# A change to a kernel

A Trainium2 kernel in raw Bass for eight cores. Each change is traced through the code before it is run; then its result is given, and at the end why.

## The inputs

From the reference program:

~~~python
kernel_name = 'mk_seq_preln_d1_jaxref_1024_e26363'
def setup_inputs(seed: int = 0):
    np.random.seed(seed)
    _w = jnp.asarray
    def _L0_attn_setup():
        import math
        import jax, jax.numpy as jnp
        import numpy as np
        D_MODEL = 1024
        N_HEADS = 16
        HEAD_DIM = D_MODEL // N_HEADS
        B, L = (2, 2048)
        EPS = 1e-05
        def _gammas():
            return jnp.array([1.0 - 2.0 ** (-5 - math.floor(8 * i / N_HEADS)) for i in range(N_HEADS)], dtype=jnp.float32)
        def _decay_mask(seq_len):
            idx = jnp.arange(seq_len)
            diff = idx[:, None] - idx[None, :]
            g = _gammas()[:, None, None]
            pow_ = g ** jnp.maximum(diff, 0).astype(jnp.float32)
            return jnp.where(diff >= 0, pow_, 0.0)
        key = jax.random.key(seed)
        ks = jax.random.split(key, 7)
        s = 1.0 / math.sqrt(D_MODEL)
        x = jax.random.normal(ks[0], (B, L, D_MODEL), dtype=jnp.float32)
        Wq = jax.random.normal(ks[1], (N_HEADS, D_MODEL, HEAD_DIM), dtype=jnp.float32) * s
        Wk = jax.random.normal(ks[2], (N_HEADS, D_MODEL, HEAD_DIM), dtype=jnp.float32) * s
        Wv = jax.random.normal(ks[3], (N_HEADS, D_MODEL, HEAD_DIM), dtype=jnp.float32) * s
        gn_weight = jnp.ones((D_MODEL,), dtype=jnp.float32)
        gn_bias = jnp.zeros((D_MODEL,), dtype=jnp.float32)
        Wout = jax.random.normal(ks[4], (D_MODEL, D_MODEL), dtype=jnp.float32) * s
        return {'x': x, 'Wq': Wq, 'Wk': Wk, 'Wv': Wv, 'gn_weight': gn_weight, 'gn_bias': gn_bias, 'Wout': Wout}
    _L0_attn_in = _L0_attn_setup()
    def _L0_ffn_setup():
        import jax, jax.numpy as jnp
        import numpy as np
        B, S, H = (2, 4096, 1024)
        E, K, I = (8, 2, 1408)
        key = jax.random.key(seed)
        ks = jax.random.split(key, 9)
        sc = 0.02
        return {'hidden_states': jax.random.normal(ks[0], (B, S, H), jnp.float32), 'gate_w': jax.random.normal(ks[1], (E, H), jnp.float32) * sc, 'w_gate': jax.random.normal(ks[2], (E, H, I), jnp.float32) * sc, 'w_up': jax.random.normal(ks[3], (E, H, I), jnp.float32) * sc, 'w_down': jax.random.normal(ks[4], (E, I, H), jnp.float32) * sc, 'sw_gate': jax.random.normal(ks[5], (H, I), jnp.float32) * sc, 'sw_up': jax.random.normal(ks[6], (H, I), jnp.float32) * sc, 'sw_down': jax.random.normal(ks[7], (I, H), jnp.float32) * sc, 'shared_gate_w': jax.random.normal(ks[8], (1, H), jnp.float32) * sc}
    _L0_ffn_in = _L0_ffn_setup()
    _d = {
        "L0_attn_x": _L0_attn_in["x"],
        "L0_attn_Wq": _L0_attn_in["Wq"],
        "L0_attn_Wk": _L0_attn_in["Wk"],
        "L0_attn_Wv": _L0_attn_in["Wv"],
        "L0_attn_gn_weight": _L0_attn_in["gn_weight"],
        "L0_attn_gn_bias": _L0_attn_in["gn_bias"],
        "L0_attn_Wout": _L0_attn_in["Wout"],
        "L0_ffn_gate_w": _L0_ffn_in["gate_w"],
        "L0_ffn_w_gate": _L0_ffn_in["w_gate"],
        "L0_ffn_w_up": _L0_ffn_in["w_up"],
        "L0_ffn_w_down": _L0_ffn_in["w_down"],
        "L0_ffn_sw_gate": _L0_ffn_in["sw_gate"],
        "L0_ffn_sw_up": _L0_ffn_in["sw_up"],
        "L0_ffn_sw_down": _L0_ffn_in["sw_down"],
        "L0_ffn_shared_gate_w": _L0_ffn_in["shared_gate_w"],
    }
    _x0 = _d["L0_attn_x"]
    _d["L0_attn_x"] = jax.random.normal(jax.random.fold_in(jax.random.key(seed), 1), (8, 4096, 1024), dtype=_x0.dtype)
    del _x0
    return _d
~~~

## The kernel

This version passes the check below. Parts that the changes do not touch are left out, as marked.

~~~python
import math
import contextlib
import numpy as np
import ml_dtypes
import concourse.bass as bass
import concourse.mybir as mybir
from concourse.bass_utils import run_bass_kernel_spmd
F32 = mybir.dt.float32
BF16 = mybir.dt.bfloat16
I32 = mybir.dt.int32
U32 = mybir.dt.uint32
AF = mybir.ActivationFunctionType
ALU = mybir.AluOpType
AX = mybir.AxisListType
L, D, NH, HE = 4096, 1024, 16, 64
C = 128
SC = 512
NSC = L // SC
NCC = SC // C
IFF = 1408
NIT = IFF // 128
NTILE = L // SC
EPS = 1e-5
ENGINES = ("tensor", "vector", "scalar", "sync", "gpsimd")
ROW = D + 32
RT = 256
REG = L + RT
WSLOT = 8 * IFF
def _gammas64():
    return np.array([1.0 - 2.0 ** (-5 - math.floor(8 * i / NH)) for i in range(NH)],
                    dtype=np.float64)
class Sem:
    def __init__(self, nc, es, name):
        self.h = es.enter_context(nc.semaphore(name))
        self.n = 0
    def up(self, k=1):
        self.n += k
        return self.h, self.n
# ... lines 39 to 51 left out
def build_nc():
# ... lines 53 to 61 left out
    wd_h = nc.dram_tensor("wd", [8, IFF, D], F32, kind="ExternalInput")
    swg_h = nc.dram_tensor("swg", [D, IFF], F32, kind="ExternalInput")
    swu_h = nc.dram_tensor("swu", [D, IFF], F32, kind="ExternalInput")
    swd_h = nc.dram_tensor("swd", [IFF, D], F32, kind="ExternalInput")
    gnwb_h = nc.dram_tensor("gnwb", [C, 16], F32, kind="ExternalInput").ap()
    qsc_h = nc.dram_tensor("qsc", [C, 8 * C], F32, kind="ExternalInput").ap()
# ... lines 68 to 73 stand in the diff
    pad_h = nc.dram_tensor("pad", [RT, ROW // 2], F32, kind="ExternalInput").ap()
    out_h = nc.dram_tensor("out", [L + RT, D], F32, kind="ExternalOutput").ap()
    combT_h = nc.dram_tensor("combT_d", [NSC, C, 8 * SC], BF16, kind="Internal").ap()
    xs_h = nc.dram_tensor("xs", [8 * REG, ROW // 2], F32, kind="Internal").ap()
    es = contextlib.ExitStack()
    sb = lambda name, shape, dt: es.enter_context(nc.sbuf_tensor(name, shape, dt))
    wout_bf = sb("wout_bf", [C, 8 * D], BF16)
# ... lines 81 to 99 stand in the diff
def rsqrt_newton(v, ve, sh, y, a, b):
    v.drain()
    v.tensor_scalar(sh.bitcast(I32), ve.bitcast(I32), 1, None, ALU.logical_shift_right)
    v.drain()
    v.tensor_scalar(y.bitcast(I32), sh.bitcast(I32), -1.0, float(0x5f3759df), ALU.mult, ALU.add)
# ... lines 105 to 107 left out
        v.drain()
        v.tensor_tensor(b, a, ve, ALU.mult)
        v.drain()
        v.scalar_tensor_tensor(y, b, 1.5, y, ALU.add, ALU.mult)
        v.drain()
# ... lines 113 to 119 stand in the diff
    bank4 = lambda i: bank(i).rearrange("p (a b) -> p a b", a=4)
    qsc = sb1("qsc_sb", [C, 8, C], F32)
    ksc = sb1("ksc_sb", [C, 8, C], F32)
    gct = sb1("gct_sb", [C, 8, HE], F32)
# ... lines 124 to 131 stand in the diff
    vt = [sb1("vt%d" % i, [C, 4, D], BF16) for i in range(2)]
    ktok = [sb1("ktok%d" % i, [C, 4, D], BF16) for i in range(2)]
# ... lines 134 to 140 stand in the diff
    gst = sb1("gst", [C, 8, NSC, 6], F32)
    gmv = sb1("gmv", [C, 8, 2], F32)
    gs = sb1("gs", [C, 2, 8], F32)
    gw = sb1("gw", [C, 6, 8], F32)
# ... lines 145 to 156 stand in the diff
        for dst, k in ((mask, "mask"), (hones, "hones"), (gnwb, "gnwb")):
            s.dma_start(out=dst[:, :], in_=dr[k]).then_inc(cl.h, 16)
    wcol = dict(q=0, k=8 * D, v=16 * D)
    wtok = {}
    for kind, s_ in zip("kvq", gl):
        wtok[kind] = s_.up(16)
    t_wout = gl[3].up(32)
    def load_weights(g):
        for kind, s_ in zip("kvq", gl):
# ... lines 166 to 173 left out
    def load_x(c, after):
        def f(s):
            wait(s, after)
            for tt in range(4):
                s.dma_start(out=x_sb[:, tt, :],
                            in_=dr["x"][c * SC + tt * C:c * SC + (tt + 1) * C, :]
                            ).then_inc(xl.h, 16)
        em("sync", f)
        return xl.up(64)
    def stats(tts, loaded):
        def f(v):
            wait(v, loaded)
            for tt in tts:
                for k in range(2):
                    v.bn_stats(bst[:, tt, k, :], x_sb[:, tt, k * 512:(k + 1) * 512])
        em("vector", f)
    def rstd():
        def f(v):
            v.drain()
            for tt in range(4):
                v.bn_aggr(mv[:, tt, :], bst[:, tt, :, :])
            v.drain()
            v.tensor_scalar_add(nw[:, 0, :], mv[:, :, 1], EPS)
            rsqrt_newton(v, *(nw[:, k, :] for k in range(5)))
            v.scalar_tensor_tensor(nw[:, 5, :], mv[:, :, 0], -1.0, nw[:, 2, :], ALU.mult,
                                   ALU.mult).then_inc(v_n.h, 1)
        em("vector", f)
        return v_n.up()
    def normalise(rstd_tok, rows_free):
        toks = []
        for tt in range(4):
            def f(a, tt=tt):
                if tt == 0:
                    wait(a, rstd_tok)
                    wait(a, rows_free)
                a.activation(xln[:, tt, :], x_sb[:, tt, :], AF.Identity,
                             scale=nw[:, 2, tt:tt + 1], bias=nw[:, 5, tt:tt + 1]
                             ).then_inc(a_n.h, 1)
# ... lines 212 to 217 stand in the diff
            for tt in range(4):
                wait(s, toks[tt])
                s.dma_start_transpose(out=xlnT[c % 2][:, :, tt * C:(tt + 1) * C],
                                      in_=xln[:, tt, :]).then_inc(tx.h, 16)
        em("sync", f)
        return tx.up(64)
# ... lines 224 to 228 left out
    gfree = [None, None]
    ready = {}
    qkv_done = {}
    def qkv(c, gi, xt_tok):
        kind, idx = groups[gi]
        bk, free = gi % 2, gfree[gi % 2]
        par = c % 2
        def pe(q):
            if gi == 0:
                wait(q, xt_tok)
            if c == 0:
                wait(q, wtok[kind])
            wait(q, free)
# ... lines 242 to 251 left out
            i.then_inc(p_g.h, 1)
        em("tensor", pe)
        done = p_g.up()
        if kind == "v":
            def ev(a):
                wait(a, done)
                a.copy(vt[par][:, idx // 2, (idx % 2) * 512:(idx % 2 + 1) * 512], bank(bk)
                       ).then_inc(a_v.h, 1)
            em("scalar", ev)
            gfree[bk] = a_v.up()
        else:
            dst, tab = (qT, qsc) if kind == "q" else (kT, ksc)
            def ev(v):
                wait(v, done)
                v.tensor_tensor(dst[par][:, idx, :].rearrange("p (a b) -> p a b", a=4), bank4(bk),
                                tab[:, idx, :].unsqueeze(1).to_broadcast([C, 4, C]), ALU.mult
                                ).then_inc(v_e.h, 1)
            em("vector", ev)
            gfree[bk] = v_e.up()
            if kind == "k":
                tok = gfree[bk]
                def tr(s):
                    wait(s, tok)
                    s.dma_start_transpose(out=ktok[par][:, :, idx * C:(idx + 1) * C],
                                          in_=kT[par][:, idx, :]).then_inc(tk.h, 16)
                em("sync", tr)
                ready[(c, "ktok")] = tk.up(16)
# ... lines 279 to 285 stand in the diff
            return
        par = c % 2
        need = [ready[(c, "ktok")], ready[(c, "v", 2 * x)], ready[(c, "v", 2 * x + 1)], st["s_add"]]
        def pe(q):
            for t in need:
                wait(q, t)
            for i in range(8):
                r = q.matmul(bank4(6 + i // 4)[:, i % 4, :], ktok[par][:, x, i * C:(i + 1) * C],
                             vt[par][:, x, i * C:(i + 1) * C], start=True, stop=True)
            r.then_inc(p_u.h, 1)
        em("tensor", pe)
        done, cast = p_u.up(), st["s_cast"]
        t_add, t_mul = v_s.up(), v_s.up()
        def ve(v):
            wait(v, done)
# ... lines 301 to 308 left out
            v.tensor_mul(S32[:, :, :], S32[:, :, :], gct[:, :, :]).then_inc(v_s.h, 1)
        em("vector", ve)
        st["s_add"] = t_add
        def ac(a):
# ... lines 313 to 333 stand in the diff
        done = p_sc.up()
# ... lines 335 to 346 stand in the diff
        need = [masked, s_ready, st["o_free"][h], ready[(c, "v", 2 * x)], ready[(c, "v", 2 * x + 1)]]
        def pe(q):
            for t in need:
# ... lines 350 to 356 stand in the diff
                    i = q.matmul(bank4(4 + h)[r, j, :],
                                 vt[par][:, x, i_ * C + hf * HE:i_ * C + (hf + 1) * HE],
                                 am[h][:, hf, j, :], start=False, stop=True)
            i.then_inc(p_o.h, 1)
        em("tensor", pe)
        done = p_o.up()
        busy = [spill_tok.get(c - 2), gn_tok.get(c - 2)] if x == 0 and h == 0 else []
        def ac(a):
            for t in busy:
                wait(a, t)
            wait(a, done)
            a.copy(cb[par][:, 4 * h:4 * h + 4, x * C:(x + 1) * C], bank4(4 + h)
                   ).then_inc(a_o.h, 1)
        em("scalar", ac)
        st["o_free"][h] = a_o.up()
    def gn_stats(c, i0, i1):
        done = (a_o.h, 8 * (c + 1))
        def f(v):
            wait(v, done)
            for i in range(i0, i1):
                r = v.bn_stats(gst[:, i, c, :], cb[c % 2][:, i, :])
            r.then_inc(v_gs.h, 1)
        em("vector", f)
        gn_tok[c] = v_gs.up()
    def spill(c):
        done = (a_o.h, 8 * (c + 1))
        def f(s):
            wait(s, done)
            s.dma_start(out=dr["combT"][c], in_=cb[c % 2][:, :, :].rearrange("p a b -> p (a b)")
                        ).then_inc(sp.h, 16)
        em("sync", f)
# ... lines 388 to 419 stand in the diff
            update_state(c, x)
            m0 = scores(c, x, 0)
            g(b, b + 1)
            outputs(c, x, 0, m0, s_ready)
            m1 = scores(c, x, 1)
# ... lines 425 to 428 left out
            if c > 0:
                gn_stats(c - 1, 2 * x, 2 * x + 2)
            g(b + 2, b + 3)
            outputs(c, x, 1, m1, s_ready)
            if ln and x == 2:
                toks = normalise(n_tok, xt[c + 1])
# ... lines 435 to 440 stand in the diff
            t_sh = shs.up(32)
            def load_shared(gp, done=qkv_done[NSC - 1]):
                wait(gp, done)
                for k, h_ in enumerate((dr["swg"], dr["swu"])):
                    gp.dma_start(out=w48[:, k * WSLOT:(k + 1) * WSLOT],
# ... lines 446 to 451 stand in the diff
        v.drain()
        for i in range(8):
            v.bn_aggr(gmv[:, i, :], gst[:, i, :, :])
        v.drain()
# ... lines 456 to 462 left out
    def gn_pe(q):
        wait(q, t_gs)
        q.matmul(bank(2)[:, 0:16], hones[:, :], gs[:, :, :].rearrange("p a b -> p (a b)"),
                 start=True, stop=True).then_inc(p_gn.h, 1)
    em("tensor", gn_pe)
    def gn_v2(v):
# ... lines 469 to 477 left out
        v.tensor_mul(s12[:, 0:8], gw[:, 2, :], gnwb[:, 0:8])
        v.drain()
        v.tensor_mul(gw[:, 5, :], gs[:, 0, :], s12[:, 0:8])
        v.drain()
        v.tensor_sub(s12[:, 8:16], gnwb[:, 8:16], gw[:, 5, :])
        v.drain()
# ... lines 484 to 491 stand in the diff
    fcst = sb2("fcst_sb", [C, 20], F32)
    iota8 = fcst[:, 0:8]
    ebase = fcst[:, 8:16]
    ptok = fcst[:, 16:20]
    tail = w01[:, 2 * WSLOT:2 * WSLOT + 2 * SC + 2 * C]
    tri = tail[:, 2 * SC:2 * SC + 2 * C]
    tbl = sb2("tbl", [C, 3, 8], I32)
# ... lines 499 to 505 stand in the diff
    cl = sem("f_comb")
    tx = [sem("f_tx0"), sem("f_tx1")]
    st = [sem("f_st0"), sem("f_st1")]
    sct = sem("f_sct")
    padw = [sem("f_pad%d" % e) for e in range(8)]
    p_w, p_gu, p_dn, p_rt, p_rk = (sem("f_" + k) for k in ("pw", "pgu", "pdn", "prt", "prk"))
    v_aff, v_w, v_h, v_dn, v_nw, v_lg, v_arg, v_m, v_rk, v_pos, v_cnt, v_pad = (
        sem("f_v" + k) for k in ("aff", "w", "h", "dn", "nw", "lg", "arg", "m", "rk", "pos", "cnt", "pad"))
    a_si, a_nm, a_ex = (sem("f_a" + k) for k in ("si", "nm", "ex"))
    t_ld = ld.up(32)
    def ld_const(s):
        s.dma_start(out=fcst[:, :], in_=dr["fcst"]).then_inc(ld.h, 16)
        s.dma_start(out=tri, in_=dr["tri"]).then_inc(ld.h, 16)
    em("sync", ld_const)
# ... lines 520 to 528 stand in the diff
        w_, row = ((dr["wg"], IFF), (dr["wu"], IFF), (dr["wd"], D))[k]
        g.dma_start(out=wslot[sl][:, b0 * row:b1 * row],
                    in_=bass.AP(w_, e * D * IFF + b0 * C * row,
                                [[row, C], [C * row, b1 - b0], [1, row]])).then_inc(wsem[sl].h, 16)
    parts = [[(0, 0, 6)], [(0, 6, 8), (1, 0, 4)], [(1, 4, 8), (2, 0, 3)], [(2, 3, NIT)]]
    def pool_first(g):
# ... lines 535 to 545 stand in the diff
        si = tail[:, 0:2 * SC].rearrange("p (a b) -> p a b", a=2)
        x1b = sb3("x1b", [C, 4 * D], F32)
        x1 = [x1a, x1b]
        xrowF = xrow[:, :, :].bitcast(F32)
        metaF = xrow[:, :, D:ROW].bitcast(F32)
        metaI = xrow[:, :, D:ROW].bitcast(I32)
# ... lines 552 to 568 left out
        base = sb3("base", [C, 5, 8], F32)
# ... lines 570 to 578 left out
        def load_x(t):
            tok = xl[t % 2].up(64)
            def f(s):
                for tt in range(4):
                    s.dma_start(out=x1[t % 2][:, tt * D:(tt + 1) * D],
                                in_=dr["x"][t * SC + tt * C:t * SC + (tt + 1) * C, :]
                                ).then_inc(xl[t % 2].h, 16)
            em("sync", f)
            return tok
        def load_combT(t, after):
            tok = cl.up(16)
            def f(s):
                wait(s, after)
                s.dma_start(out=combT[:, :, :].rearrange("p a b -> p (a b)"),
                            in_=dr["combT"][t]).then_inc(cl.h, 16)
            em("sync", f)
            return tok
        def load_pad(after):
            def f(s):
                wait(s, after)
                s.dma_start(out=padv.rearrange("p (k c) -> p k c", k=2),
                            in_=dr["pad"].rearrange("(k p) c -> p k c", p=C)).then_inc(ld.h, 16)
# ... lines 601 to 603 left out
            def f(v):
                wait(v, loaded)
                for dt in range(8):
                    i = v.tensor_scalar(combT[:, dt, :], combT[:, dt, :], s12[:, dt:dt + 1],
                                        s12[:, 8 + dt:9 + dt], ALU.mult, ALU.add)
                i.then_inc(v_aff.h, 1)
# ... lines 610 to 612 left out
        def wout(t, ready, x_loaded):
            toks = []
            for g in range(8):
                tl, dc = g // 2, g % 2
                free = wbank_free[g % 2]
                def pe(q, g=g, tl=tl, dc=dc, free=free):
                    if g == 0:
                        wait(q, ready)
                    wait(q, free)
                    for dt in range(8):
                        i = q.matmul(bank(g % 2), combT[:, dt, tl * C:(tl + 1) * C],
                                     wout_bf[:, dt * D + dc * 512:dt * D + (dc + 1) * 512],
                                     start=(dt == 0), stop=(dt == 7))
                    i.then_inc(p_w.h, 1)
                em("tensor", pe)
                done = p_w.up()
                def ve(v, g=g, tl=tl, dc=dc, done=done):
                    if g == 0:
                        wait(v, x_loaded)
                    wait(v, done)
                    xs_ = x1[t % 2][:, tl * D + dc * 512:tl * D + (dc + 1) * 512]
                    v.tensor_add(xs_, xs_, bank(g % 2)).then_inc(v_w.h, 1)
# ... lines 635 to 650 left out
        def norm(t, rstd, rows_free):
            toks = []
            for tl in range(4):
                def f(a, tl=tl):
                    if tl == 0:
                        wait(a, rstd)
                        wait(a, rows_free)
                    a.activation(xrow[:, tl, 0:D], x1[t % 2][:, tl * D:(tl + 1) * D], AF.Identity,
                                 scale=nw[:, 2, tl:tl + 1], bias=nw[:, 5, tl:tl + 1]
                                 ).then_inc(a_nm.h, 1)
                em("scalar", f)
                toks.append(a_nm.up())
            tok = tx[t % 2].up(64)
            def tr(s):
                for tl in range(4):
                    wait(s, toks[tl])
# ... lines 667 to 670 left out
        def router_logits(t, xt_ready):
            free = wbank_free[0]
            def pe(q):
                wait(q, xt_ready)
                wait(q, free)
                for tl in range(4):
                    for dt in range(8):
                        i = q.matmul(bank(0)[:, tl * 16:tl * 16 + 9],
                                     xT2[t % 2][:, dt, tl * C:(tl + 1) * C],
                                     gate9_bf[:, dt * 9:(dt + 1) * 9],
                                     start=(dt == 0), stop=(dt == 7))
                i.then_inc(p_rt.h, 1)
            em("tensor", pe)
            done = p_rt.up()
            t_lg, t_arg = v_lg.up(), v_arg.up()
            t_ex, t_m = a_ex.up(), v_m.up()
            def v1(v):
                wait(v, done)
# ... lines 689 to 706 left out
                v.tensor_add(msk[:, :].rearrange("p (b c) -> p b c", b=4), oh[0][:, :, :],
                             oh[1][:, :, :]).then_inc(v_m.h, 1)
# ... lines 709 to 730 left out
        def router_rank_pe(t, t_m):
            free = wbank_free[1]
            def pe(q):
                wait(q, t_m)
                wait(q, free)
                q.matmul(bank(1)[:, 0:32], tri[:, 0:C], msk[:, :], start=True, stop=True)
                q.matmul(bank(1)[:, 32:64], tri[:, C:2 * C], msk[:, :], start=True,
                         stop=True).then_inc(p_rk.h, 1)
            em("tensor", pe)
            return p_rk.up()
        def router_rank_v(t, done):
# ... lines 742 to 745 left out
            def v2(v):
                wait(v, done)
# ... lines 748 to 799 left out
        def gate_up(t, xt_ready, after_it):
            for it in range(NIT):
                gb, ub = bank(2 + 2 * (it % 2)), bank(3 + 2 * (it % 2))
                free = h_hist[-2]
                def pe(q, it=it, gb=gb, ub=ub, free=free):
                    if it == 0:
                        wait(q, xt_ready)
                        if t == 0:
                            wait(q, shw)
                    wait(q, free)
                    for w, b_ in ((0, gb), (1, ub)):
                        for dt in range(8):
                            i = q.matmul(b_, wslot[w][:, dt * IFF + it * C:dt * IFF + (it + 1) * C],
                                         xT2[t % 2][:, dt, :], start=(dt == 0), stop=(dt == 7))
                    i.then_inc(p_gu.h, 1)
                em("tensor", pe)
                done, silu, hd = p_gu.up(), a_si.up(), v_h.up()
                def ac(a, it=it, gb=gb, done=done):
                    wait(a, done)
# ... lines 819 to 828 left out
        def down(t):
            h_done = h_hist[-1]
            store_toks = []
            tok = st[t % 2].up(64)
            for g in range(8):
                tl, dc = g // 2, g % 2
                db = bank(6 + g % 2)
                free = dn_free[g % 2]
                def pe(q, g=g, tl=tl, dc=dc, db=db, free=free):
                    if g == 0:
                        wait(q, h_done)
                        if t == 0:
                            wait(q, t_wd)
                    wait(q, free)
                    for it in range(NIT):
                        i = q.matmul(db, h_sb[:, it, tl * C:(tl + 1) * C],
                                     wslot[2][:, it * D + dc * 512:it * D + (dc + 1) * 512],
                                     start=(it == 0), stop=(it == NIT - 1))
                    i.then_inc(p_dn.h, 1)
                em("tensor", pe)
                done = p_dn.up()
                def ve(v, tl=tl, dc=dc, db=db, done=done):
                    wait(v, done)
# ... lines 852 to 856 left out
                if dc == 1:
                    store_toks.append(dn_free[1])
            return tok, store_toks
        def store(t, store_toks):
            def f(s):
                for tl in range(4):
                    wait(s, store_toks[tl])
# ... lines 864 to 875 stand in the diff
        for t in range(NTILE):
            nxt = t + 1 < NTILE
            st8 = {}
            if nxt:
                comb_tok = load_combT(t + 1, wpe)
# ... lines 881 to 886 left out
            def aff_next():
                if nxt:
                    st8["aff"] = affine(t + 1, comb_tok)
            gate_up(t, xt_tok[t], {1: rank_pe, 3: rank_v, 6: aff_next})
            if nxt:
                wpe, rstd = wout(t + 1, st8["aff"], x_tok[t + 1])
                xt_tok[t + 1] = norm(t + 1, rstd, sct_tok[t])
# ... lines 894 to 900 stand in the diff
        cnt_tok = st8["cnt"]
# ... lines 902 to 914 stand in the diff
        ("xfull", "xfree", "gu", "si", "h", "y", "yfull", "yfree", "mfull", "mfree", "expert"))
    acc = [sem("r_acc%d" % e) for e in range(8)]
    take = lambda q, s_, k=1: q.wait_ge(s_, k).then_inc(s_, -k)
    t_pad = [padw[e].up(32) for e in range(8)]
    out_stored = [(st[i].h, st[i].n) for i in range(2)]
# ... lines 920 to 924 left out
    def pool_pads(g):
        wait(g, pad_tok)
        wait(g, (v_pad.h, v_pad.n))
        for e in range(8):
            for k in range(2):
                g.indirect_dma_start(
                    out=dr["xs"],
# ... lines 932 to 937 stand in the diff
        total, row = s.alloc_register("total"), s.alloc_register("row")
        for e in range(8):
# ... lines 940 to 949 stand in the diff
                                  ).then_inc(r_xfull, 16)
# ... lines 951 to 963 stand in the diff
                for it in range(NIT):
                    take(a, r_gu)
                    a.activation(rsi[:, it % 4, :], bank(2 + it % 4)[:, 0:RT],
                                 AF.Silu).then_inc(r_si, 1)
                take(a, r_mfull, 16)
# ... lines 969 to 977 left out
    def dve_routed(v):
        wait(v, cnt_tok)
        for e, n in expert_tiles(v):
            with v.Fori(0, n, 1):
                for it in range(NIT):
                    take(v, r_si)
                    v.tensor_mul(h[:, it, :], rsi[:, it % 4, :],
                                 bank(2 + it % 4)[:, RT:2 * RT]).then_inc(r_h, 1)
# ... lines 986 to 1001 stand in the diff
            next_part(e, 0)
            g.reg_mov(left, n)
            with contextlib.ExitStack() as skip:
                for i in range(L // RT):
# ... lines 1006 to 1015 left out
                    g.sem_inc(r_mfree, 1)
# ... lines 1017 to 1019 left out
                with g.If_lt(n, i):
                    next_part(e, i)
    em("gpsimd", pool_routed)
    v_dn_last = dn_done
# ... lines 1024 to 1030 stand in the diff
                wait(q, wtok[(e, k)])
            q.sem_inc(r_expert, 1)
            wg, wu, wd = wslot[sl], wslot[sl + 1], wslot[sl + 2]
            with q.Fori(0, n, 1):
                take(q, r_xfull, 16)
# ... lines 1036 to 1045 left out
                for hf in range(2):
                    for dc in range(2):
                        for it in range(NIT):
# ... lines 1049 to 1054 left out
                            if hf == 0 and dc == 0 and it == 0:
                                i.then_inc(r_xfree, 1)
                        i.then_inc(r_y, 1)
    em("tensor", pe_routed)
def _make_consts():
    g64 = _gammas64()
    gp = g64[0::2]
    l = np.arange(C, dtype=np.float64)
    rows = lambda a: np.ascontiguousarray(np.broadcast_to(
        a.reshape(1, -1), (C, a.size)).astype(np.float32))
# ... lines 1065 to 1070 stand in the diff
    fcst[:, 0:8] = np.arange(8)
    fcst[:, 8:16] = np.arange(8) * REG
    fcst[:, 16:20] = np.arange(4)[None, :] * C + np.arange(C)[:, None]
    tri = np.ones((C, 2 * C), dtype=np.float32)
# ... lines 1075 to 1081 stand in the diff
    x = f32("L0_attn_x")
    wq = np.ascontiguousarray(np.transpose(f32("L0_attn_Wq"), (1, 0, 2)).reshape(D, D))
    wk = np.ascontiguousarray(np.transpose(f32("L0_attn_Wk"), (1, 0, 2)).reshape(D, D))
    wv = np.ascontiguousarray(np.transpose(f32("L0_attn_Wv"), (1, 0, 2)).reshape(D, D))
    wout = f32("L0_attn_Wout")
# ... lines 1087 to 1090 left out
    gnwb = np.ascontiguousarray(np.concatenate([gnw, gnb], axis=1))
    nc = build_nc()
    shared = dict(wq=wq, wk=wk, wv=wv, wout=wout, gate9=gate9, gnwb=gnwb,
                  wg=f32("L0_ffn_w_gate"), wu=f32("L0_ffn_w_up"), wd=f32("L0_ffn_w_down"),
                  swg=f32("L0_ffn_sw_gate"), swu=f32("L0_ffn_sw_up"),
# ... lines 1096 to 1100 left out
~~~

## The check

Each version is built for the chip and then run in the instruction-level simulator with its race detector on. The run must end, and the outputs must be finite and agree with the reference within bounds. A version can fail by a data race, a semaphore race, a deadlock, NaN or inf, wrong values, a read of memory that it has not written, or a refusal by the build. The simulator fills memory that was never written with NaN and refuses most reads of bytes that still belong to an earlier tile.

## Change 1, to the kernel above

~~~diff
--- before.py
+++ after.py
@@ -68,6 +68,7 @@
     ksc_h = nc.dram_tensor("ksc", [C, 8 * C], F32, kind="ExternalInput").ap()
     gct_h = nc.dram_tensor("gct", [C, 8 * HE], F32, kind="ExternalInput").ap()
     mask_h = nc.dram_tensor("mask", [C, C], BF16, kind="ExternalInput").ap()
+    eye_h = nc.dram_tensor("eye", [C, C], BF16, kind="ExternalInput").ap()
     hones_h = nc.dram_tensor("hones", [C, C], F32, kind="ExternalInput").ap()
     fcst_h = nc.dram_tensor("fcst", [C, 20], F32, kind="ExternalInput").ap()
     tri_h = nc.dram_tensor("tri", [C, 2 * C], BF16, kind="ExternalInput").ap()
@@ -81,19 +82,20 @@
     gate9_bf = sb("gate9_bf", [C, 8 * 9], BF16)
     s12 = sb("s12", [C, 16], F32)
     w48 = sb("w48", [C, 24 * D], BF16)
+    xca = sb("xca", [C, 12 * D], BF16)
     em = Emitter(nc)
     with contextlib.ExitStack() as p1es:
         sb1 = lambda name, shape, dt: p1es.enter_context(nc.sbuf_tensor(name, shape, dt))
-        shw = emit_attention(nc, p1es, em, sb1, dict(
+        shw, x0_tok, comb0_tok = emit_attention(nc, p1es, em, sb1, dict(
             x=x_h, combT=combT_h, wq=wq_h, wk=wk_h, wv=wv_h, wout=wout_h, gate9=gate9_h,
-            swg=swg_h, swu=swu_h, qsc=qsc_h, ksc=ksc_h, gct=gct_h, mask=mask_h, hones=hones_h,
-            gnwb=gnwb_h), w48, wout_bf, gate9_bf, s12)
+            swg=swg_h, swu=swu_h, qsc=qsc_h, ksc=ksc_h, gct=gct_h, mask=mask_h, hones=hones_h, eye=eye_h,
+            gnwb=gnwb_h), w48, xca, wout_bf, gate9_bf, s12)
         em.flush_block()
     with contextlib.ExitStack() as p2es:
         sb2 = lambda name, shape, dt: p2es.enter_context(nc.sbuf_tensor(name, shape, dt))
         emit_ffn(nc, es, em, sb2, dict(
             x=x_h, combT=combT_h, out=out_h, wg=wg_h, wu=wu_h, wd=wd_h, xs=xs_h, pad=pad_h, swd=swd_h,
-            fcst=fcst_h, tri=tri_h), w48, wout_bf, gate9_bf, s12, shw)
+            fcst=fcst_h, tri=tri_h), w48, xca, wout_bf, gate9_bf, s12, shw, x0_tok, comb0_tok)
         em.flush_block()
     es.close()
     return nc
@@ -113,7 +115,7 @@
 def wait(e, tok):
     if tok is not None and tok[1] > 0:
         e.wait_ge(tok[0], tok[1])
-def emit_attention(nc, es, em, sb1, dr, w48, wout_bf, gate9_bf, s12):
+def emit_attention(nc, es, em, sb1, dr, w48, xca, wout_bf, gate9_bf, s12):
     sem = lambda name: Sem(nc, es, "a_" + name)
     psum = es.enter_context(nc.psum_tensor("att_ps", [C, 8 * 512], F32))
     bank = lambda i: psum[:, i * 512:(i + 1) * 512]
@@ -124,8 +126,10 @@
     mask = sb1("mask_sb", [C, C], BF16)
     hones = sb1("hones_sb", [C, C], F32)
     gnwb = sb1("gnwb_sb", [C, 16], F32)
-    x_sb = sb1("x_sb", [C, 4, D], F32)
-    xln = sb1("xln_sb", [C, 4, D], BF16)
+    x_sb = xca[:, 0:8 * D].bitcast(F32).rearrange("p (a b) -> p a b", a=4)
+    xln = xca[:, 8 * D:12 * D].rearrange("p (a b) -> p a b", a=4)
+    eye = sb1("eye_sb", [C, C], BF16)
+    warm = sb1("warm", [C, 2], F32)
     xlnT = [sb1("xlnT%d" % i, [C, 8, SC], BF16) for i in range(2)]
     qT = [sb1("qT%d" % i, [C, 8, SC], BF16) for i in range(2)]
     kT = [sb1("kT%d" % i, [C, 8, SC], BF16) for i in range(2)]
@@ -134,7 +138,7 @@
     cb = [sb1("cb%d" % i, [C, 8, SC], BF16) for i in range(2)]
     am = [sb1("am%d" % i, [C, 2, 4, C], BF16) for i in range(2)]
     S32 = sb1("S32", [C, 8, HE], F32)
-    sbd = [sb1("sbd%d" % i, [C, 8, C], BF16) for i in range(2)]
+    sbd = [sb1("sbd%d" % i, [C, 8, C], BF16) for i in range(3)]
     bst = sb1("a_bst", [C, 4, 2, 6], F32)
     mv = sb1("a_mv", [C, 4, 2], F32)
     nw = sb1("a_nw", [C, 6, 4], F32)
@@ -145,12 +149,17 @@
     cl, wl, xl, tx, tk, sp = (sem(k) for k in ("cl", "wl", "xl", "tx", "tk", "sp"))
     gl = [sem("gl%d" % i) for i in range(4)]
     shs = sem("shw")
-    p_g, p_u, p_sc, p_o, p_gn = (sem("p" + k) for k in ("g", "u", "sc", "o", "gn"))
+    c0 = sem("c0")
+    p_g, p_u, p_sc, p_o, p_gn, p_t = (sem("p" + k) for k in ("g", "u", "sc", "o", "gn", "t"))
+    v_t = sem("vt")
     v_e, v_m, v_s, v_n, v_gs, v_gn, v_z = (
         sem("v" + k) for k in ("e", "m", "s", "n", "gs", "gn", "z"))
     a_v, a_o, a_s, a_n = (sem("s" + k) for k in ("v", "o", "s", "n"))
+    el = sem("el")
+    t_eye = el.up(16)
     t_cl = cl.up(16 * 6)
     def load_const(s):
+        s.dma_start(out=eye[:, :], in_=dr["eye"]).then_inc(el.h, 16)
         for dst, k in ((qsc, "qsc"), (ksc, "ksc"), (gct, "gct")):
             s.dma_start(out=dst[:, :, :], in_=dr[k].rearrange("p (a b) -> p a b", a=8)
                         ).then_inc(cl.h, 16)
@@ -212,6 +221,26 @@
             em("scalar", f)
             toks.append(a_n.up())
         return toks
+    def transpose_first(toks):
+        for tt in range(4):
+            view = bank(2 + tt).bitcast(BF16)
+            def pe(q, tt=tt, view=view):
+                if tt == 0:
+                    wait(q, t_eye)
+                wait(q, toks[tt])
+                for dt in range(8):
+                    i = q.transpose(view[:, dt * C:(dt + 1) * C], xln[:, tt, dt * C:(dt + 1) * C],
+                                    eye[:, :])
+                i.then_inc(p_t.h, 1)
+            em("tensor", pe)
+            done = p_t.up()
+            def ev(v, tt=tt, view=view, done=done):
+                wait(v, done)
+                v.tensor_copy(xlnT[0][:, :, tt * C:(tt + 1) * C],
+                              view.rearrange("p (a b) -> p a b", a=8)).then_inc(v_t.h, 1)
+            em("vector", ev)
+            v_t.up()
+        return done, (v_t.h, v_t.n)
     def transpose_rows(c, toks, free):
         def f(s):
             wait(s, free)
@@ -279,7 +308,7 @@
         ready[(c, kind, idx)] = gfree[bk]
         if gi == len(groups) - 1:
             qkv_done[c] = done
-    st = dict(s_add=None, s_cast=None, mask=None, o_free=[None, None])
+    st = dict(s_add=None, s_cast=None, bank={}, o_free=[None, None])
     def update_state(c, x):
         n = 4 * c + x
         if n == 4 * NSC - 1:
@@ -313,21 +342,22 @@
             wait(a, t_mul)
             for hf in range(2):
                 r = slice(hf * HE, (hf + 1) * HE)
-                i = a.copy(sbd[(n + 1) % 2][r, :, r], S32[r, :, :])
+                i = a.copy(sbd[(n + 1) % 3][r, :, r], S32[r, :, :])
             i.then_inc(a_s.h, 1)
         em("scalar", ac)
         st["s_cast"] = a_s.up()
-    def scores(c, x, h):
+    def scores(c, x, h, b0=2):
         par = c % 2
+        free = st["bank"].get(b0) or (gfree if b0 == 0 else [])
         need = [ready[(c, "q", 4 * h + j)] for j in range(4)] + \
-               [ready[(c, "k", 4 * h + j)] for j in range(4)] + [st["mask"]]
+               [ready[(c, "k", 4 * h + j)] for j in range(4)] + free
         def pe(q):
             for t in need:
                 wait(q, t)
             for j in range(4):
                 for hf in range(2):
                     r = slice(hf * HE, (hf + 1) * HE)
-                    i = q.matmul(bank4(2 + hf)[:, j, :], kT[par][r, 4 * h + j, x * C:(x + 1) * C],
+                    i = q.matmul(bank4(b0 + hf)[:, j, :], kT[par][r, 4 * h + j, x * C:(x + 1) * C],
                                  qT[par][r, 4 * h + j, x * C:(x + 1) * C], start=True, stop=True)
             i.then_inc(p_sc.h, 1)
         em("tensor", pe)
@@ -335,12 +365,13 @@
         def ve(v):
             wait(v, done)
             for hf in range(2):
-                i = v.tensor_tensor(am[h][:, hf, :, :], bank4(2 + hf),
+                i = v.tensor_tensor(am[h][:, hf, :, :], bank4(b0 + hf),
                                     mask[:, :].unsqueeze(1).to_broadcast([C, 4, C]), ALU.mult)
             i.then_inc(v_m.h, 1)
         em("vector", ve)
-        st["mask"] = v_m.up()
-        return st["mask"]
+        tok = v_m.up()
+        st["bank"][b0] = [tok]
+        return tok
     spill_tok, gn_tok = {}, {}
     def outputs(c, x, h, masked, s_ready):
         par, n = c % 2, 4 * c + x
@@ -350,7 +381,7 @@
                 wait(q, t)
             for j in range(4):
                 i_ = 4 * h + j
-                q.matmul(bank4(4 + h)[:, j, :], sbd[n % 2][:, i_, :],
+                q.matmul(bank4(4 + h)[:, j, :], sbd[n % 3][:, i_, :],
                          qT[par][:, i_, x * C:(x + 1) * C], start=True, stop=False)
                 for hf in range(2):
                     r = slice(hf * HE, (hf + 1) * HE)
@@ -388,32 +419,44 @@
         spill_tok[c] = sp.up(16)
     t_z = v_z.up()
     def init(v):
-        for i in range(2):
+        for i in range(3):
             v.memset(sbd[i][:, :, :], 0.0)
         v.memset(S32[:, :, :], 0.0)
+        v.memset(warm[:, :], 0.0)
         v.drain().then_inc(v_z.h, 1)
     em("vector", init)
-    em("scalar", lambda a: wait(a, t_z))
+    def warm_up(a):
+        wait(a, t_z)
+        a.activation(warm[:, 1:2], warm[:, 0:1], AF.Identity)
+    em("scalar", warm_up)
     em("tensor", lambda q: wait(q, t_z))
     x_tok = load_x(0, None)
     em("sync", load_const)
     xt = {}
-    for c in range(2):
-        stats(range(4), x_tok)
-        toks = normalise(rstd(), xt.get(c - 1))
-        x_tok = load_x(c + 1, toks[3])
-        xt[c] = transpose_rows(c, toks, None)
-        if c == 0:
-            em("vector", lambda v: wait(v, t_cl))
+    stats(range(4), x_tok)
+    toks = normalise(rstd(), None)
+    x_tok = load_x(1, toks[3])
+    rows_read, xt[0] = transpose_first(toks)
+    em("vector", lambda v: wait(v, t_cl))
+    stats(range(4), x_tok)
+    toks = normalise(rstd(), rows_read)
+    x_tok = load_x(2, toks[3])
+    xt[1] = transpose_rows(1, toks, None)
     for gi in range(24):
         qkv(0, gi, xt[0])
-    for c in range(NSC):
-        nxt = c + 1 < NSC
+    def first_comb(after):
+        done = spill_tok[0]
+        def f(sy):
+            wait(sy, after)
+            wait(sy, done)
+            sy.dma_start(out=xca[:, 8 * D:12 * D], in_=dr["combT"][0]).then_inc(c0.h, 16)
+        em("sync", f)
+        return c0.up(16)
+    for c in range(NSC - 1):
         ln = c + 2 < NSC
         def g(*gis):
-            if nxt:
-                for gi in gis:
-                    qkv(c + 1, gi, xt[c + 1])
+            for gi in gis:
+                qkv(c + 1, gi, xt[c + 1])
         for x in range(4):
             b = 6 * x
             s_ready = st["s_cast"]
@@ -435,6 +478,9 @@
                 xt[c + 2] = transpose_rows(c + 2, toks, qkv_done[c])
                 if c + 3 < NSC:
                     x_tok = load_x(c + 3, toks[3])
+                else:
+                    x_tok = load_x(0, toks[3])
+                    comb_tok = first_comb(xt[NSC - 1])
             g(b + 4, b + 5)
         spill(c)
         if c == NSC - 2:
@@ -446,6 +492,22 @@
                                  in_=bass.AP(h_, 0, [[IFF, C], [C * IFF, 8], [1, IFF]])
                                  ).then_inc(shs.h, 16)
             em("gpsimd", load_shared)
+    c = NSC - 1
+    s_ready = {0: st["s_cast"]}
+    update_state(c, 0)
+    s_ready[1] = st["s_cast"]
+    m = {(0, 0): scores(c, 0, 0), (0, 1): scores(c, 0, 1, 0)}
+    for x in range(4):
+        outputs(c, x, 0, m[x, 0], s_ready[x])
+        if x < 3:
+            update_state(c, x + 1)
+            s_ready[x + 2] = st["s_cast"]
+            m[x + 1, 0] = scores(c, x + 1, 0)
+        gn_stats(c - 1, 2 * x, 2 * x + 2)
+        outputs(c, x, 1, m[x, 1], s_ready[x])
+        if x < 3:
+            m[x + 1, 1] = scores(c, x + 1, 1, 0)
+    spill(c)
     gn_stats(NSC - 1, 0, 8)
     t_gs = v_gn.up()
     def gn_v1(v):
@@ -484,8 +546,8 @@
     em("vector", gn_v2)
     em("sync", lambda s: wait(s, spill_tok[NSC - 1]))
     em("gpsimd", lambda g: wait(g, t_wout))
-    return t_sh
-def emit_ffn(nc, es, em, sb2, dr, w01, wout_bf, gate9_bf, s12, shw):
+    return t_sh, x_tok, comb_tok
+def emit_ffn(nc, es, em, sb2, dr, w01, xca, wout_bf, gate9_bf, s12, shw, x0_tok, comb0_tok):
     sem = lambda name: Sem(nc, es, name)
     psum = es.enter_context(nc.psum_tensor("ffn_ps", [C, 8 * 512], F32))
     bank = lambda i: psum[:, i * 512:(i + 1) * 512]
@@ -499,7 +561,7 @@
     padp = sb2("padp", [C, 16], I32)
     w234 = sb2("w234", [C, 3 * WSLOT], BF16)
     wslot = [w01[:, 0:WSLOT], w01[:, WSLOT:2 * WSLOT]] + \
-            [w234[:, i * WSLOT:(i + 1) * WSLOT] for i in range(3)]
+            [w234[:, i * WSLOT:(i + 1) * WSLOT] for i in range(3)] + [xca[:, 0:WSLOT]]
     ld = sem("f_ld")
     wsem = [sem("f_w%d" % i) for i in range(6)]
     xl = [sem("f_x0"), sem("f_x1")]
@@ -520,9 +582,9 @@
     swd_s = sem("f_swd")
     t_wd = swd_s.up(16)
     def ld_swd(g):
+        wait(g, xt_tok[0])
         g.dma_start(out=wslot[2], in_=bass.AP(dr["swd"], 0, [[D, C], [C * D, NIT], [1, D]])
                     ).then_inc(swd_s.h, 16)
-    em("gpsimd", ld_swd)
     wtok = {(e, k): wsem[3 * ((e + 1) % 2) + k].up(32) for e in range(8) for k in range(3)}
     def load_expert(g, e, k, b0, b1):
         sl = 3 * ((e + 1) % 2) + k
@@ -535,11 +597,10 @@
         for part in parts[:2] + [[(1, 4, 8)]]:
             for k, b0, b1 in part:
                 load_expert(g, 0, k, b0, b1)
-    em("gpsimd", pool_first)
     with contextlib.ExitStack() as des:
         sb3 = lambda name, shape, dt: des.enter_context(nc.sbuf_tensor(name, shape, dt))
-        x1a = sb3("x1a", [C, 4 * D], F32)
-        combT = sb3("combT", [C, 8, SC], BF16)
+        x1a = xca[:, 0:8 * D].bitcast(F32)
+        combT = xca[:, 8 * D:12 * D].rearrange("p (a b) -> p a b", a=8)
         padv = combT[:, 0:5, :].rearrange("p a b -> p (a b)")[:, 0:2 * ROW].bitcast(F32)
         xT2a = sb3("xln2T0", [C, 8, SC], BF16)
         xrow = sb3("xrow", [C, 4, ROW], BF16)
@@ -864,12 +925,12 @@
                     s.dma_start(out=dr["out"][t * SC + tl * C:t * SC + (tl + 1) * C, :],
                                 in_=x1[t % 2][:, tl * D:(tl + 1) * D]).then_inc(st[t % 2].h, 16)
             em("sync", f)
-        x_tok = {0: load_x(0)}
-        comb_tok = load_combT(0, None)
-        x_tok[1] = load_x(1)
+        x_tok = {0: x0_tok, 1: load_x(1)}
+        comb_tok = comb0_tok
         aff = affine(0, comb_tok)
         wpe, rstd = wout(0, aff, x_tok[0])
         xt_tok = {0: norm(0, rstd, None)}
+        em("gpsimd", ld_swd)
         t_m = router_logits(0, xt_tok[0])
         sct_tok = {}
         st_tok = {}
@@ -894,7 +955,12 @@
             st_tok[t], store_toks = down(t)
             if nxt:
                 t_m = router_logits(t + 1, xt_tok[t + 1])
-            store(t, store_toks)
+            if t == 0:
+                em("gpsimd", pool_first)
+            if nxt:
+                store(t, store_toks)
+            if t == NTILE - 2:
+                gu6 = (p_gu.h, p_gu.n)
             if t + 2 < NTILE:
                 em("sync", lambda s, tok=st_tok[t]: wait(s, tok))
                 x_tok[t + 2] = load_x(t + 2)
@@ -902,13 +968,11 @@
         pad = padv
         dn_done = (v_dn.h, v_dn.n)
         wout_done = wpe
-    w5t = sb2("w5", [C, WSLOT], BF16)
-    wslot = wslot + [w5t[:, :]]
     xT = sb2("r_xT", [C, 8, RT], BF16)
     h = sb2("r_h", [C, NIT, RT], BF16)
     rsi = sb2("r_si", [C, 4, RT], BF16)
+    meta_f = sb2("r_meta", [C, 2, (ROW - D) // 2], F32)
     ysb = sb2("r_y", [C, 2, D], F32)
-    meta_f = sb2("r_meta", [C, 2, (ROW - D) // 2], F32)
     meta_i = meta_f[:, :, :].bitcast(I32)
     r_xfull, r_xfree, r_gu, r_si, r_h, r_y, r_yfull, r_yfree, r_mfull, r_mfree, r_expert = (
         es.enter_context(nc.semaphore("r_" + k)) for k in
@@ -932,6 +996,17 @@
                     out_offset=bass.IndirectOffsetOnAxis(ap=padp[:, 2 * e + k:2 * e + k + 1], axis=0),
                     in_=pad[:, k * ROW // 2:(k + 1) * ROW // 2], in_offset=None).then_inc(padw[e].h, 16)
     em("gpsimd", pool_pads)
+    def sp_first(s):
+        wait(s, gu6)
+        wait(s, sct_tok[NTILE - 1])
+        for e in range(8):
+            wait(s, t_pad[e])
+        s.dma_start_transpose(out=xT[:, :, :], in_=dr["xs"].bitcast(BF16)[0:RT, 0:D]
+                              ).then_inc(r_xfull, 16)
+        s.dma_start(out=meta_f[:, :, :], in_=dr["xs"][0:RT, D // 2:ROW // 2].rearrange(
+            "(b p) c -> p b c", p=C)).then_inc(r_mfull, 16)
+    em("sync", sp_first)
+    store(NTILE - 1, store_toks)
     def sp_routed(s):
         wait(s, cnt_tok)
         ends = [s.alloc_register("end%d" % e) for e in range(8)]
@@ -940,10 +1015,13 @@
             s.reg_load(ends[e], tbl[0:1, 1, e:e + 1])
         s.reg_load(total, tbl[0:1, 2, 0:1])
         s.reg_mov(row, 0)
-        wait(s, sct_tok[NTILE - 1])
-        for e in range(8):
-            wait(s, t_pad[e])
-        with s.Fori(0, total, 1):
+        def advance():
+            s.reg_add(row, row, RT)
+            for e in range(7):
+                with s.If_eq(row, ends[e]):
+                    s.reg_mov(row, (e + 1) * REG)
+        advance()
+        with s.Fori(1, total, 1):
             r = s.snap(row, min_val=0, max_val=8 * REG - RT)
             take(s, r_xfree)
             s.dma_start_transpose(out=xT[:, :, :], in_=dr["xs"].bitcast(BF16)[bass.ds(r, RT), 0:D]
@@ -951,13 +1029,11 @@
             take(s, r_mfree)
             s.dma_start(out=meta_f[:, :, :], in_=dr["xs"][bass.ds(r, RT), D // 2:ROW // 2].rearrange(
                 "(b p) c -> p b c", p=C)).then_inc(r_mfull, 16)
-            s.reg_add(row, row, RT)
-            for e in range(7):
-                with s.If_eq(row, ends[e]):
-                    s.reg_mov(row, (e + 1) * REG)
+            advance()
     em("sync", sp_routed)
     def act_routed(a):
         wait(a, cnt_tok)
+        wait(a, out_stored[1])
         a.sem_inc(r_yfree, 1)
         for e, n in expert_tiles(a):
             with a.Fori(0, n, 1):
@@ -986,16 +1062,15 @@
     em("vector", dve_routed)
     def pool_routed(g):
         wait(g, cnt_tok)
-        wait(g, wout_done)
-        for tok in out_stored + t_pad:
+        for tok in [wout_done, out_stored[0]] + t_pad:
             wait(g, tok)
-        g.sem_inc(r_mfree, 1)
         for k, b0, b1 in ((2, 0, 3), (2, 3, NIT)):
             load_expert(g, 0, k, b0, b1)
         def next_part(e, i):
             if e + 1 < 8 and i < 4:
                 for k, b0, b1 in parts[i]:
                     load_expert(g, e + 1, k, b0, b1)
+        wait(g, out_stored[1])
         left = g.alloc_register("left")
         for e, n in expert_tiles(g):
             take(g, r_expert)
@@ -1024,7 +1099,6 @@
     def pe_routed(q):
         wait(q, cnt_tok)
         wait(q, v_dn_last)
-        q.sem_inc(r_xfree, 1)
         for e, n in expert_tiles(q):
             sl = 3 * ((e + 1) % 2)
             for k in range(2):
@@ -1065,6 +1139,7 @@
     qsc = rows(gp[:, None] ** l[None, :] / 8.0)
     ksc = rows(gp[:, None] ** -l[None, :])
     gct = rows(np.repeat((gp ** C)[:, None], HE, axis=1))
+    eye = np.eye(C, dtype=ml_dtypes.bfloat16)
     mask = np.triu(np.ones((C, C))).astype(ml_dtypes.bfloat16)
     hones = np.kron(np.eye(2), np.full((HE, HE), 1.0 / HE)).astype(np.float32)
     fcst = np.zeros((C, 20), dtype=np.float32)
@@ -1075,7 +1150,7 @@
     tri[:, 0:C] = np.triu(tri[:, 0:C], 1)
     pad = np.zeros((RT, ROW // 2), dtype=np.float32)
     pad.view(np.int32)[:, D // 2] = L + np.arange(RT)
-    return dict(qsc=qsc, ksc=ksc, gct=gct, mask=mask, hones=hones, fcst=fcst,
+    return dict(qsc=qsc, ksc=ksc, gct=gct, mask=mask, hones=hones, eye=eye, fcst=fcst,
                 tri=tri.astype(ml_dtypes.bfloat16), pad=pad)
 def kernel(**inputs):
     f32 = lambda k: np.ascontiguousarray(np.asarray(inputs[k], dtype=np.float32))
~~~

### Trace

Step 1. The diff, in order.
- New DRAM input `eye`, BF16 [128,128].
- Persistent `xca` [C, 12*D] BF16. Attention now returns the shared-weight, x and comb tokens.
- `x_sb` and `xln` become views of `xca`. `eye` and `warm` are new, and `sbd` goes from 2 to 3 buffers.
- New semaphores `c0`, `p_t`, `v_t`, `el`, and an eye load.
- `transpose_first` runs PE transposes into banks 2..5 with DVE copies into `xlnT[0]`.
- `scores` takes a bank base `b0`, and the state buffers rotate mod 3.
- `init` and `warm_up` change. The prologue is unrolled, `first_comb` is added, and chunk 7 gets its own loop with scores in banks 0 and 1.
- FFN: slot 5 is `xca[:, 0:WSLOT]`, `x1a` and `combT` are views of `xca`, and `ld_swd` and `pool_first` are issued later.
- Routed part: `sp_first` prefetches `xT` and `meta_f`, the last store follows it, `w5t` goes away, `meta_f` precedes `ysb`, and the initial increments of `r_xfree` and `r_mfree` go.
- The `eye` constant is created on the host.

Step 2. Views. `x_sb` is 8192 BF16 elements seen as 4096 F32, [4,1024]. `xln` is elements 8192..12287, [4,1024]. Slot 5 needs 8*1408 = 11264 elements of the 12288. All of them fit inside `xca`.

Step 3. Does attention still fit in SBUF? The persistent part gained 24576 bytes and phase 1 lost 16384 + 8192, so that exchange is even. `eye`, `warm` and the third `sbd` come on top, and the phase is large, so bytes are added per partition.
- Persistent: `wout_bf` 16384, `gate9_bf` 144, `s12` 64, `w48` 24*1024*2 = 49152, `xca` 24576. Sum 90320.
- Tables: `qsc` 4096, `ksc` 4096, `gct` 2048, `mask` 256, `hones` 512, `gnwb` 64, `eye` 256, `warm` 8. Sum 11336.
- Pairs of 8192: `xlnT`, `qT`, `kT`, `vt`, `ktok`, `cb`, six pairs. Sum 98304.
- Rest: `am` 4096, `S32` 2048, `sbd` 3*2048 = 6144, `bst` 192, `mv` 32, `nw` 96, `gst` 8*8*6*4 = 1536, `gmv` 64, `gs` 64, `gw` 192. Sum 14464.
Total: 90320 + 11336 + 98304 + 14464 = 214424 bytes.

Step 4. Against which limit? The Trainium skill's SBUF page gives 224 KiB active per partition less 16 KiB for DMA descriptor scratch, about 208 KiB, which is 212992. The total is 1432 bytes above that. The old version on the same list: 65744 persistent, 11072 tables, 24576 for `x_sb` and `xln`, 98304, 12416, giving 212112. That fits with 880 bytes to spare. The growth is 2048 + 256 + 8 = 2312.

Step 5. Could the sum be overstated? Each tensor comes from its own `sb` or `sb1` call, and both stacks stay open across `emit_attention`. `p1es` closes only after it, so nothing is released in between. Any allocation in an unseen line could only raise the total. Padding could only raise it too. The one soft point is the word "about" before 208 KiB: a scratch smaller by 1432 bytes would admit the kernel. The passing FFN puts `si` and `tri` into the tail of `w01` and the pad into `combT`, which suggests a limit near this one.

Step 6. FFN space: `x1a` and `combT` (24576) moved into `xca` (24576), so the peak inside `des` is unchanged. The routed part loses 22528 for `w5t` and keeps `xca`. No new pressure there.

Step 7. `transpose_first`. Each bank view has 1024 BF16 slots, and 8 transposes of 128 fill it in dense, even, aligned runs. The output dtype equals the input dtype, as the skill's PSUM page demands of transposes. `wait(q, t_eye)` covers `eye`, and `toks[tt]` covers `xln`. The copy waits for `p_t`. `qkv(0,0)` waits for `v_t` at 4, so PE cannot reach banks 2..5 before the copies end. The second `normalise` waits for `rows_read` (`p_t` at 4) before rewriting `xln`.

Step 8. Score banks 0 and 1 in chunk 7. The first use with `b0=0` takes `gfree`, the last evacuations of both QKV banks. Later uses wait for the mask token stored under 0. Banks 2 and 3 wait for the token stored under 2; their first use has `[]`, and step 7 covers it. `am[h]` is rewritten only after `outputs(c,x,h)`: the scores for x+1 are issued on PE after those outputs, so `p_sc` implies the earlier PE reads ended.

Step 9. `sbd` mod 3. At n = 28, `update_state(7,0)` casts n+1 = 29 into slot 2 and `update_state(7,1)` casts 30 into slot 0. Outputs n = 28 read slot 1. Slot 0 was last read by n = 27, and that PE work precedes the state matmuls whose `p_u` leads to the cast. The `update_state(7,2)` cast of 31 goes to slot 1. It is issued after `outputs(7,1,0)`, which follows both outputs of x = 0. Three slots carry the lookahead.

Step 10. Early loads. At c = 5, `load_x(0, toks[3])` follows the last activation that reads `x_sb`, and `first_comb` waits for `xt[7]` and `spill_tok[0]` before writing the `xln` bytes. Both tokens are carried into the FFN just as `shw` is. How released semaphore numbers are handed out is not printed.

Step 11. Slot 5 and the prefetch. `load_expert(g, 0, 2, ...)` waits for `wout_done`, `out_stored[0]` and `t_pad`, which are the readers of `combT`, `x1a` and `pad`. In `sp_first`, `xT` lies over `xT2a`, last read by tile 6 and covered by `gu6`. `meta_f` lies at about 11776 from the start of that region, inside `xrow` (8192..16640), covered by `sct_tok[7]`. `ysb` reaches `x1b`, and `r_yfree` is given only after `out_stored[1]`. The trip count drops by one in `Fori(1, total, 1)`, matching the prefetched tile.

Step 12. Does the SP order deadlock? `sp_first` waits for pads, whose Pool work waits for `pad_tok` and `v_pad`, neither of which depends on the last store. ACT waits for `out_stored[1]`, issued right after `sp_first`. No cycle shows.

Step 13. Weighing. The ordering changes close on printed waits. The byte sum of the attention phase does not: 214424 against 212992, where the previous version had 880 bytes left and 2312 were added. That would be met on every schedule, while the kernel is being built, at one of the last `sb1` calls of attention. The forecast is a build refusal for lack of SBUF space, the remaining doubt being the exact size of the reserve.

Verdict before the run: the build refuses it (chance of passing: 23 in 100).

### Result

The version was refused by the build.

~~~text
AssertionError: ran out of SBUF while allocating tensor gst (dt.float32[128, 8, 8, 6]); need 1536B, have 224B (base=229120, top=229344)
  line 1167, in kernel: nc = build_nc()
  line 89, in build_nc: shw, x0_tok, comb0_tok = emit_attention(nc, p1es, em, sb1, dict(
  line 145, in emit_attention: gst = sb1("gst", [C, 8, NSC, 6], F32)
  line 88, in <lambda>: sb1 = lambda name, shape, dt: p1es.enter_context(nc.sbuf_tensor(name, shape, dt))
~~~

## Trying a fix

Steps 3 and 4 found this: `gst` needs 1536 bytes at base 229120, while top 229344 leaves 224. With `gmv`, `gs` and `gw`, 1632 bytes must go. `gct` stores every decay `HE` times; two copies free 1984 and retain `eye`, `warm` and three `sbd` slots.

~~~diff
--- before.py
+++ after.py
@@ -67,5 +67,5 @@
     qsc_h = nc.dram_tensor("qsc", [C, 8 * C], F32, kind="ExternalInput").ap()
     ksc_h = nc.dram_tensor("ksc", [C, 8 * C], F32, kind="ExternalInput").ap()
-    gct_h = nc.dram_tensor("gct", [C, 8 * HE], F32, kind="ExternalInput").ap()
+    gct_h = nc.dram_tensor("gct", [C, 8 * 2], F32, kind="ExternalInput").ap()
     mask_h = nc.dram_tensor("mask", [C, C], BF16, kind="ExternalInput").ap()
     eye_h = nc.dram_tensor("eye", [C, C], BF16, kind="ExternalInput").ap()
@@ -123,5 +123,5 @@
     qsc = sb1("qsc_sb", [C, 8, C], F32)
     ksc = sb1("ksc_sb", [C, 8, C], F32)
-    gct = sb1("gct_sb", [C, 8, HE], F32)
+    gct = sb1("gct_sb", [C, 8, 2], F32)
     mask = sb1("mask_sb", [C, C], BF16)
     hones = sb1("hones_sb", [C, C], F32)
@@ -336,5 +336,6 @@
             i.then_inc(v_s.h, 1)
             v.drain()
-            v.tensor_mul(S32[:, :, :], S32[:, :, :], gct[:, :, :]).then_inc(v_s.h, 1)
+            v.tensor_mul(S32[:, :, :], S32[:, :, :],
+                         gct[:, :, 0].unsqueeze(2).to_broadcast([C, 8, HE])).then_inc(v_s.h, 1)
         em("vector", ve)
         st["s_add"] = t_add
@@ -1139,5 +1140,5 @@
     qsc = rows(gp[:, None] ** l[None, :] / 8.0)
     ksc = rows(gp[:, None] ** -l[None, :])
-    gct = rows(np.repeat((gp ** C)[:, None], HE, axis=1))
+    gct = rows(np.repeat((gp ** C)[:, None], 2, axis=1))
     eye = np.eye(C, dtype=ml_dtypes.bfloat16)
     mask = np.triu(np.ones((C, C))).astype(ml_dtypes.bfloat16)
~~~

The last attention tensor should end at 230976 - 1984 = 228992, leaving 352 bytes below 229344. The broadcast multiplies by the same decay values and keeps the semaphore increment. Risks are a use of `gct` in a left-out line, the broadcast on the last dimension, and a fault beyond allocation, chiefly in tokens carried across the phases. The printed waits otherwise support a pass. Chance of passing: 76 in 100.

The patched version passed the check.

The pass confirms that the shortened `gct` frees enough space and that the last-dimension broadcast is accepted with correct values. It cures the fault for the check (the patched version was not run on a chip). The early loads, the prefetch and the three `sbd` slots stay, and nothing of the change is given up. The forecast's 352 spare bytes are arithmetic, not printed by the run. Its worry about left-out uses of `gct` did not materialise.

## Why change 1 failed

The rule is that all SBUF tensors open at once must end at or below the allocator's top, on every partition. It comes from the allocator's message and matches the Trainium skill's SBUF page, which sets descriptor scratch aside from the active bytes. Before the change two `sbd` buffers, and no `eye` or `warm`, kept attention within that room. No semaphore or order of instructions bears on it.

On a chip. The build refuses this version, so no program exists and nothing reaches a chip.

The trace in hindsight. The forecast was right. Steps 3 and 4 decided it: the raw sum of 214424 and the growth of 2312 recount exactly. Step 4 is false at "fits with 880 bytes to spare": the message's top is 229344, so above 16384 only 212960 bytes exist, and 212112 leaves at most 848, less the padding. Step 13 repeats the false 880. Step 4's 1432 is right against 212992, but the real excess is 1632: the top adds 32 bytes, and the message's base lies 168 bytes above 16384 plus the raw sum of the tensors before `gst`. So step 5's "a scratch smaller by 1432 bytes would admit the kernel" is false too. The result settles the doubt over "about 208 KiB". Step 10 rested on semaphore handling that is not printed, and the patched version, which keeps those early loads, passes.

To carry over. When a change adds a buffer to a phase that may be near the SBUF limit, add up every tensor live together in bytes, allowing for padding. If space is short, look first for a table that repeats one value along its free dimension, since a broadcast read can replace the copies and leave the buffer rotation alone.
